# A change to a kernel

A Trainium2 kernel in raw Bass. Each change is traced through the code before it is run; then its result is given, and at the end why.

## The inputs

From the reference program:

~~~python
kernel_name = 'mk_conv_attn_hybrid_d2_conv_nchw256_r2_608108'
~~~

The reference program's inputs, by name, type and shape:

~~~text
x: float32 [8, 128, 32, 32]
L0_conv_wq: float32 [16, 128]
L0_conv_bq: float32 [16]
L0_conv_wk: float32 [16, 128]
L0_conv_bk: float32 [16]
L0_conv_wv: float32 [128, 128]
L0_conv_bv: float32 [128]
L1_attn_g_in_w: float32 [384, 128]
L1_attn_g_in_b: float32 [384]
L1_attn_g_out_w: float32 [128, 128]
L1_attn_g_out_b: float32 [128]
L1_attn_t_in_w: float32 [384, 128]
L1_attn_t_in_b: float32 [384]
L1_attn_t_out_w: float32 [128, 128]
L1_attn_t_out_b: float32 [128]
L1_attn_fus_w1: float32 [256, 256]
L1_attn_fus_b1: float32 [256]
L1_attn_fus_w2: float32 [128, 256]
L1_attn_fus_b2: float32 [128]
L1_attn_ffn_w1: float32 [256, 128]
L1_attn_ffn_b1: float32 [256]
L1_attn_ffn_w2: float32 [128, 256]
L1_attn_ffn_b2: float32 [128]
L1_attn_gn_g: float32 [128]
L1_attn_gn_b: float32 [128]
L1_attn_fn_g: float32 [128]
L1_attn_fn_b: float32 [128]
L1_ffn_gate_w: float32 [128, 8]
L1_ffn_gate_b: float32 [8]
L1_ffn_w1: float32 [8, 128, 512]
L1_ffn_b1: float32 [8, 512]
L1_ffn_w2: float32 [8, 512, 128]
L1_ffn_b2: float32 [8, 128]
~~~

## The kernel

This version passes the check below. Parts that the changes do not touch are left out, as marked.

~~~python
from contextlib import ExitStack
import numpy as np
import concourse.bass as bass
from concourse import mybir
F32 = mybir.dt.float32
BF16 = mybir.dt.bfloat16
U32 = mybir.dt.uint32
ALU = mybir.AluOpType
ACT = mybir.ActivationFunctionType
AX = mybir.AxisListType
P = 128
B = 8
N = 1024
C = 128
NT = N // P
HT = NT // 2
HN = N // 2
D = 16
HEADS = C // D
QH = 4
# ... lines 21 to 30 left out
KROWS = TERMS * D
KM = KROWS + 3
GROUPS = 2 * NT
TILES = GROUPS * QH
E = 8
# ... lines 36 to 39 left out
ROW = C + 4
# ... lines 41 to 46 left out
NORM_STEPS = HT + 3
# ... lines 48 to 50 left out
HEAD_USES = (
    [("x_tokens", h) for h in range(2)] + [("conv_qk", h) for h in range(2)]
    + [("conv_v", h) for h in range(2)] + [("conv_max", t) for t in range(2 * NT)] + [("conv_guard",)]
    + [u for h in range(2) for u in
# ... lines 55 to 61 stand in the diff
HEAD_TURNS = [(len(HEAD_USES) + 1) // 2, len(HEAD_USES) // 2]
TAIL_USES = (
    [("o_tokens", q, h) for q in range(QUADS) for h in range(2)]
    + [("o_channels", w, h) for w in range(2) for h in range(2)]
    + [("fuse1", m, h) for h in range(2) for m in range(2)] + [("fuse2", h) for h in range(2)]
    + [("x1_channels", h) for h in range(2)]
    + [("ffn1", m, h) for h in range(2) for m in range(2)] + [("ffn2", h) for h in range(2)]
    + [("n2_channels", h) for h in range(2)] + [("logits",), ("ranks",)]
# ... lines 70 to 96 stand in the diff
    for n in range(TILES):
        while has_next and done < TILES and n >= 8 and done < (n - 8) * TILES / 48:
            s.append((ahead, ("max_tile", next_quad, done)))
            done += 1
        s.append((0, ("score_tile", quad, n)))
        if n % QH == QH - 1 and n >= QH:
            s.append((0, ("pv_group", quad, n // QH - 1)))
            if n // QH - 1 == NT - 1:
                s.append((0, ("o_copy", quad, 0)))
    if has_next:
# ... lines 107 to 143 stand in the diff
    x_b = x.rearrange("b c h w -> b c (h w)")
    out_b = out.rearrange("b c h w -> b c (h w)")
    parts_d = nc.dram_tensor("parts_d", [B, 3, 3, C, N], BF16).ap()
# ... lines 147 to 152 stand in the diff
    with ctx:
        def sb(name, shape, dt=F32):
            return ctx.enter_context(nc.sbuf_tensor(name, shape, dt))
        def sem(name):
            return ctx.enter_context(nc.semaphore(name))
        bank = [ctx.enter_context(nc.psum_tensor(f"bank{i}", [P, HN], F32)) for i in range(8)]
# ... lines 159 to 162 left out
        tail_ps = bank[7]
# ... lines 164 to 172 left out
        gT = sb("gT", [P, 3, C])
# ... lines 174 to 194 left out
        t_tok = sb("t_tok", [P, NT, C])
        a_tok = sb("a_tok", [P, NT, C])
        a_cm = sb("a_cm", [P, N])
# ... lines 198 to 226 left out
        t_old = sb("t_old", [P, NT, C])
        a_old = sb("a_old", [P, NT, C])
# ... lines 229 to 232 left out
        x1 = sb("x1", [P, NT, C])
        stats2 = sb("stats2", [P, HT, 6])
        mv2 = sb("mv2", [P, HT, 3])
        rstd2 = sb("rstd2", [P, HT])
        rows = sb("rows", [P, NT, ROW])
# ... lines 238 to 269 left out
        weights_filled = sem("weights_filled")
# ... lines 271 to 277 stand in the diff
        split_out = sem("split_out")
# ... lines 279 to 285 left out
        a_made = sem("a_made")
# ... lines 287 to 303 left out
        tail_full = sem("tail_full")
        tail_free = sem("tail_free")
        hid_made = sem("hid_made")
        bias_added = sem("bias_added")
        norm2_step = sem("norm2_step")
        norm2_rstd = sem("norm2_rstd")
        u_normed = sem("u_normed")
# ... lines 311 to 313 left out
        t2_made = sem("t2_made")
        t2_out = sem("t2_out")
        n2_made = sem("n2_made")
# ... lines 317 to 341 left out
        def after(eng, s, count):
            if not isinstance(count, int) or count > 0:
                eng.wait_ge(s, count)
        def head_fill(pe, b, use):
            k = HEAD_BANK[use]
            after(pe, head_free[k], b * HEAD_TURNS[k] + HEAD_TURN[use])
            return head_ps[k], head_full[k]
        def head_read(eng, b, use):
            k = HEAD_BANK[use]
            after(eng, head_full[k], b * HEAD_TURNS[k] + HEAD_TURN[use] + 1)
            return head_ps[k], head_free[k]
        def head_done(eng, b, *uses):
            for use in uses:
                k = HEAD_BANK[use]
                after(eng, head_free[k], b * HEAD_TURNS[k] + HEAD_TURN[use] + 1)
# ... lines 357 to 363 stand in the diff
            def take(order, i):
                for ahead, (name, *args) in order:
# ... lines 366 to 375 stand in the diff
        NAT = [("cqk", None, 2 * D), ("cv", wv, P)]
# ... lines 377 to 400 left out
        def _(sp):
# ... lines 402 to 425 left out
            for dst, src in loads:
                sp.dma_start(dst, src).then_inc(weights_in, 16)
# ... lines 428 to 431 left out
            for e in range(E * CT // NT):
                sp.dma_start(rows_d[e * NT * P:(e + 1) * NT * P, :].rearrange("(t p) r -> p t r", p=P),
                             rows[:, :, :]).then_inc(scratch_zeroed, 16)
            def load_x(b):
                if not (isinstance(b, int) and b == 0):
# ... lines 437 to 448 stand in the diff
                sp.dma_start(parts_d[b, w].rearrange("s c n -> c s n")[0:rows_], parts[0:rows_, :, :])\
# ... lines 450 to 456 stand in the diff
                      .then_inc(cstacks_in, 16)
                    sp.dma_start(ck_stack[D * r:D * r + D, :], parts_d[b, 0, K_PART[r], D:2 * D, :])\
                      .then_inc(cstacks_in, 16)
            def conv_guard(b):
                head_done(sp, b, ("conv_guard",))
                for s in range(3):
                    dst = cq_stack[KROWS + s:KROWS + s + 1, :].rearrange("a (t p) -> a t p", p=P)
                    sp.dma_start(dst, cneg_rows[s * NT:s * NT + NT, :]).then_inc(cguard_in, 16)
            def local_qkv(b, i):
# ... lines 466 to 469 left out
            def global_stacks(b, quad):
# ... lines 471 to 474 left out
                for r in range(TERMS):
                    for w, st, part in ((1, q_stack[quad], Q_PART[r]), (2, k_stack[quad], K_PART[r])):
                        src = parts_d[b, w, part].rearrange("(h d) n -> d h n", d=D)
                        sp.dma_start(st[D * r:D * r + D, :, :], src[:, quad * QH:(quad + 1) * QH, :])\
                          .then_inc(gstacks_in[quad], 16)
            def guard(b, quad):
                after(sp, max_free, b * 2 * (TILES + 1) + (quad + 1) * (TILES + 1))
# ... lines 482 to 488 stand in the diff
                    after(sp, out_, (b + 1) * HT * 32)
                after(sp, scratch_zeroed, SCRATCH_LOADS * 16)
                win = bass.AP(kv_d, (b * (N + 2 * PAD) + 2 * g * P) * 2 * C,
                              [[2 * C, P], [P * 2 * C, 2], [1, WIN * 2 * C]])
                sp.dma_start(kv_win[:, :, :, :].rearrange("p i w c -> p i (w c)"), win).then_inc(kv_in, 16)
                sp.dma_start(ql_tok[:, :, :],
                             ql_d[b, 2 * g * P:(2 * g + 2) * P, :].rearrange("(i p) c -> p i c", p=P))\
                  .then_inc(kv_in, 16)
            def norm_t2(b, h):
                if h == 1:
# ... lines 499 to 507 stand in the diff
                sp.wait_ge(ext_full, e * 3)
# ... lines 509 to 528 left out
        def _(pool):
# ... lines 530 to 567 left out
            pool.memset(stats[:, 0, 0:1], 0.0).then_inc(consts_made, 1)
# ... lines 569 to 581 stand in the diff
                for i in range(2):
# ... lines 583 to 588 stand in the diff
                        lprod[:, i, :, :].rearrange("p w (h d) -> p w h d", d=LD),
# ... lines 590 to 602 stand in the diff
                after(pool, affine_step, b * 6 + h * 1 + 1)
                pool.tensor_tensor(x1[:, t, :], x1[:, t, :], wide(BC["gn_b"]), ALU.add).then_inc(x1_made, 1)
                after(pool, x1_made, b * 2 + h + 1)
# ... lines 606 to 612 stand in the diff
                after(pool, affine_step, b * 6 + 2 + 2 * h + 1)
# ... lines 614 to 621 stand in the diff
                for i in range(NT):
# ... lines 623 to 630 stand in the diff
                    if i * P % HN == 0:
                        pool.wait_ge(t2_out, B * 16)
                        pool.wait_ge(ey_made[c], nth)
                    pool.indirect_dma_start(t2_d, bass.IndirectOffsetOnAxis(ap=token_e[:, i:i + 1], axis=0),
                                            y_e[:, i, :], None, bounds_check=last_token, oob_is_err=False,
                                            compute_op=ALU.add).then_inc(ey_out, 16)
        @block.tensor
        def _(pe):
            mm = nc.tensor.matmul
# ... lines 640 to 691 left out
            def conv_pv(b, i):
# ... lines 693 to 697 left out
                for j in range(NT):
                    last = mm(ps[:, 0:C + 1], cprob[:, j, (i % HT) * P:(i % HT + 1) * P], cv_tok[:, j, :],
                              start=(j == 0), stop=(j == NT - 1))
                last.then_inc(full, 1)
            def a_channels(b, h):
                ps, full = head_fill(pe, b, ("a_channels", h))
                after(pe, a_made, b * 2 + h + 1)
                for i in range(HT):
                    last = turn(ps[:, i * P:(i + 1) * P], a_tok[:, HT * h + i, :])
                last.then_inc(full, 1)
            def global_qk(b, w, h):
                ps, full = head_fill(pe, b, ("global_qk", w, h))
                head_done(pe, b, ("a_channels", h))
                mm(ps[:, :], gT[:, w, :], a_cm[:, h * HN:(h + 1) * HN], start=True, stop=True).then_inc(full, 1)
            def local_qkv(b, i):
# ... lines 713 to 723 stand in the diff
            def max_tile(b, quad, n):
# ... lines 725 to 730 left out
            def guard(b, quad):
# ... lines 732 to 735 left out
            def score_tile(b, quad, n):
# ... lines 737 to 742 left out
                half, j = g // NT, g % NT
                mm(score_ps[n % 2][:, :], k_stack[quad][0:KM, h, j * P:(j + 1) * P],
                   q_stack[quad][0:KM, h, half * HN:(half + 1) * HN], start=True, stop=True).then_inc(score_full, 1)
            def pv_group(b, quad, g):
                half, j = g // NT, g % NT
                after(pe, exp_made, b * 2 * TILES + quad * TILES + g * QH + QH)
# ... lines 749 to 755 stand in the diff
                last.then_inc(pv_made, 1)
            def o_tokens(b, quad, h):
                tail_fill_at(b, ("o_tokens", quad, h))
                after(pe, o_copied, b * 4 + quad * 2 + h + 1)
                for i in range(HT):
                    last = turn(tail_ps[:, i * P:(i + 1) * P], o_raw[:, quad, h, i * P:(i + 1) * P])
                last.then_inc(tail_full, 1)
            def tail_fill_at(b, use):
                after(pe, tail_free, tail_count(b, use))
            def o_channels(b, w, h):
                tail_fill_at(b, ("o_channels", w, h))
                if w == 1 and h == 0:
                    after(pe, ol_made, (b + 1) * 4)
                for i in range(HT):
                    t = HT * h + i
                    src = og_tok[:, t, :, :, :].rearrange("p q h d -> p (q h d)") if w == 0 else ol_tok[:, t, :]
                    last = turn(tail_ps[:, i * P:(i + 1) * P], src)
                last.then_inc(tail_full, 1)
            def fuse1(b, m, h):
                tail_fill_at(b, ("fuse1", m, h))
                for k, w in enumerate((fgT, flT)):
                    last = mm(tail_ps[:, :], w[:, m * C:(m + 1) * C], y_cm[:, k, h * HN:(h + 1) * HN],
                              start=(k == 0), stop=(k == 1))
                last.then_inc(tail_full, 1)
# ... lines 780 to 808 left out
            def logits(b):
                tail_fill_at(b, ("logits",))
                for i in range(NT):
                    last = mm(tail_ps[:, i * E:(i + 1) * E], y_cm[:, 1, i * P:(i + 1) * P], gate[:, :],
                              start=True, stop=True)
                last.then_inc(tail_full, 1)
            def ranks(b):
# ... lines 816 to 819 left out
                mm(tail_ps[:, NT * E:2 * NT * E], ones[:, :], oh, start=True, stop=True).then_inc(tail_full, 1)
            walk(pe, dict(x_tokens=x_tokens, conv_qk=conv_qk, conv_v=conv_v, conv_max=conv_max,
                          conv_guard=conv_guard, conv_exp=conv_exp, conv_pv=conv_pv, a_channels=a_channels,
                          global_qk=global_qk, local_qkv=local_qkv, global_v=global_v, max_tile=max_tile,
# ... lines 824 to 830 stand in the diff
                    if c != 1:
                        pe.wait_ge(ext_free, e * 3 + c // 2)
                    for i in range(n // P):
                        last = turn(bank[c % 2][:, i * P:(i + 1) * P], rows_e[:, lo // P + i, 0:C])
                    last.then_inc(ext_full, 1)
# ... lines 836 to 849 left out
                for c, (lo, n) in enumerate(XT_CHUNKS):
# ... lines 851 to 854 left out
                    for i in range(n // P):
                        for f in range(FC):
                            last = mm(bank[6 + c % 2][:, i * C:(i + 1) * C], hid_e[f][:, lo + i * P:lo + (i + 1) * P],
# ... lines 858 to 860 left out
            with pe.Fori(0, B) as b:
                for k in range(2):
                    pe.wait_ge(fin_in[k], b * 16 + 16)
                    pe.wait_ge(fin_made[k], b)
                    for i in range(HT):
                        last = turn(bank[k][:, i * P:(i + 1) * P], fin_tok[k][:, i, :])
                    last.then_inc(fin_full[k], 1)
        @block.scalar
        def _(act):
            def to(dst, src, **kw):
                return nc.scalar.activation(dst, src, ACT.Identity if kw else ACT.Copy, **kw)
            act.wait_ge(weights_used, len(NAT) + 5)
# ... lines 873 to 879 stand in the diff
                ps, free = head_read(act, b, use)
# ... lines 881 to 884 left out
                to(split_x[0:rows_, n], ps[0:rows_, :], bias=bias, scale=scale)\
                    .then_inc(free, 1)
            def conv_qk(b, h):
                split_load(b, ("conv_qk", h), 0, h, 2 * D, cols[0:2 * D, COL["conv"]:COL["conv"] + 1], 1.0)
            def global_qk(b, w, h):
# ... lines 890 to 893 left out
            def conv_guard(b):
                ps, free = head_read(act, b, ("conv_guard",))
                after(act, cguard_in, b * 48)
                to(cneg_rows[:, :], ps[:, :].bitcast(BF16)[0:3 * NT, 0:P]).then_inc(free, 1)
            def conv_exp(b, h, j):
                ps, free = head_read(act, b, ("conv_exp", h, j))
# ... lines 900 to 903 left out
                nc.scalar.activation(cprob[:, j, :], ps[:, :], ACT.Exp).then_inc(free, 1)
# ... lines 905 to 911 stand in the diff
                g, h = n // QH, n % QH
                if h == 0 and not (isinstance(b, int) and b == 0 and quad == 0 and g < 2):
                    after(act, pv_made, b * 2 * GROUPS + quad * GROUPS + g - 1)
                nc.scalar.activation(prob[:, g % 2, h, :], score_ps[n % 2][:, :], ACT.Exp).then_inc(exp_made, 1)
            def o_copy(b, quad, h):
                after(act, pv_made, b * 2 * GROUPS + quad * GROUPS + (h + 1) * NT)
# ... lines 918 to 924 stand in the diff
            def tail_wait(b, use):
                after(act, tail_full, tail_count(b, use) + 1)
            def o_channels(b, w, h):
                tail_wait(b, ("o_channels", w, h))
                to(y_cm[:, w, h * HN:(h + 1) * HN], tail_ps[:, :]).then_inc(tail_free, 1)
            def silu(b, use, count, bias):
                tail_wait(b, use)
# ... lines 932 to 934 left out
                to(half_t[:, :], tail_ps[:, :], bias=bias, scale=0.5).then_inc(tail_free, 1)
            def fuse1(b, m, h):
                silu(b, ("fuse1", m, h), 2 * h + m, hcols[:, 1 + m:2 + m])
            def ffn1(b, m, h):
                silu(b, ("ffn1", m, h), 4 + 2 * h + m, hcols[:, 3 + m:4 + m])
            def x1_channels(b, h):
                tail_wait(b, ("x1_channels", h))
                to(y_cm[:, 0, h * HN:(h + 1) * HN], tail_ps[:, :]).then_inc(tail_free, 1)
            def n2_channels(b, h):
                tail_wait(b, ("n2_channels", h))
                to(y_cm[:, 1, h * HN:(h + 1) * HN], tail_ps[:, :]).then_inc(tail_free, 1)
            def ranks(b):
                after(act, route_step, b * ROUTE_STEPS + 2)
# ... lines 948 to 954 stand in the diff
                to(b1_e[:, :], b1c[:, bass.ds(e * FC, FC)]).then_inc(eb1_made, 1)
                for c, (lo, n) in enumerate(XT_CHUNKS):
# ... lines 957 to 975 left out
        def _(dve):
# ... lines 977 to 1037 left out
            def statistics(src, st, mv_, step, n):
                for i in range(HT):
                    v.bn_stats(st[:, i, :], src[:, i, :]).then_inc(step, 1)
                after(dve, step, n + HT)
                v.tensor_tensor(mv_[:, :, 0], st[:, :, 1], st[:, :, 4], ALU.add)
                v.tensor_tensor(mv_[:, :, 2], st[:, :, 1], st[:, :, 4], ALU.subtract)
                v.tensor_tensor(mv_[:, :, 1], st[:, :, 2], st[:, :, 5], ALU.add).then_inc(step, 1)
                after(dve, step, n + HT + 1)
                v.tensor_scalar(mv_[:, :, 0], mv_[:, :, 0], 0.5, None, ALU.mult)
                v.tensor_scalar(mv_[:, :, 1], mv_[:, :, 1], 1.0 / C, EPS, ALU.mult, ALU.add)
                v.tensor_tensor(mv_[:, :, 2], mv_[:, :, 2], mv_[:, :, 2], ALU.mult).then_inc(step, 1)
                after(dve, step, n + HT + 2)
                v.scalar_tensor_tensor(mv_[:, :, 1], mv_[:, :, 2], 0.25, mv_[:, :, 1], ALU.mult, ALU.add)\
                    .then_inc(step, 1)
            def normalise(dst, src, mv_, rstd_):
                for i in range(HT):
# ... lines 1054 to 1067 stand in the diff
                ps, free = head_read(dve, b, ("local_qkv", i))
                if not (isinstance(b, int) and b == 0 and i < 2):
                    after(dve, lqkv_out[i % 2], b * HT * 32 + i // 2 * 32)
                v.tensor_tensor(lqkv[:, i % 2, :], ps[:, 0:3 * C],
# ... lines 1072 to 1084 stand in the diff
                v.tensor_reduce(gmax[:, h, i, j:j + 1], max_ps[max_bank(quad, n)][:, :], AX.X, ALU.max)\
                    .then_inc(max_free, 1)
            def guard(b, quad):
# ... lines 1088 to 1098 left out
            def tail_wait(b, use):
                after(dve, tail_full, tail_count(b, use) + 1)
            def o_tokens(b, quad, h):
                tail_wait(b, ("o_tokens", quad, h))
                ps = tail_ps[:, :].rearrange("p (t h c) -> p t h c", h=QH, c=CG)
                n = b * 4 + quad * 2 + h
                v.reciprocal(grecip[:, :, :], ps[:, :, :, D]).then_inc(grecip_made, 1)
                after(dve, grecip_made, n + 1)
# ... lines 1107 to 1113 stand in the diff
                                lprod[:, :, :, :].rearrange("p i w (h d) -> p (i w h) d", d=LD), AX.X, ALU.add)\
                    .then_inc(local_step, 1)
                after(dve, local_step, n + 1)
                v.tensor_tensor(ls[:, :, :, :], ls[:, :, :, :], lmask[:, 2 * g:2 * g + 2, :, :], ALU.add)\
                    .then_inc(local_step, 1)
                after(dve, local_step, n + 2)
                v.tensor_reduce(lmx[:, :, :], ls[:, :, :, :].rearrange("p i w h -> p i h w"), AX.X, ALU.max)\
                    .then_inc(local_step, 1)
# ... lines 1122 to 1127 stand in the diff
                after(dve, local_step, n + 5)
                v.reciprocal(lsum[:, :, :], lsum[:, :, :]).then_inc(local_step, 1)
# ... lines 1130 to 1135 stand in the diff
                v.tensor_reduce(ol_tok[:, 2 * g:2 * g + 2, :],
                                lprod[:, :, :, :].rearrange("p i w c -> p i c w"), AX.X, ALU.add).then_inc(ol_made, 1)
            def silu(b, use, m, h):
                tail_done(dve, b, use)
                v.scalar_tensor_tensor(hid[:, m, h * HN:(h + 1) * HN], tanh_t[:, :], 1.0, half_t[:, :],
                                       ALU.add, ALU.mult).then_inc(hid_made, 1)
            def fuse1(b, m, h):
                silu(b, ("fuse1", m, h), m, h)
            def ffn1(b, m, h):
                silu(b, ("ffn1", m, h), m, h)
            def residual(b, use, h):
                tail_wait(b, use)
                t = slice(HT * h, HT * h + HT)
                v.tensor_tensor(x1[:, t, :], tail_ps[:, :].rearrange("p (t c) -> p t c", c=C), a_old[:, t, :],
                                ALU.add).then_inc(tail_free, 1)
            def fuse2(b, h):
# ... lines 1152 to 1154 left out
                residual(b, ("fuse2", h), h)
            def ffn2(b, h):
                after(dve, x1_bias, b * 2 + h + 1)
# ... lines 1158 to 1188 stand in the diff
                k = [0]
# ... lines 1190 to 1193 left out
                v.tensor_tensor(lg[:, :, :], tail_ps[:, 0:NT * E].rearrange("p (t e) -> p t e", e=E),
                                gate_bc[:, None, :].to_broadcast([P, NT, E]), ALU.add)\
                    .then_inc(tail_free, 1)
# ... lines 1197 to 1206 left out
            def ranks(b):
# ... lines 1208 to 1218 left out
                tail_wait(b, ("ranks",))
# ... lines 1220 to 1224 left out
                v.tensor_copy(cum[:, 0, :], cum[:, NT, :]).then_inc(tail_free, 1)
                step(v.tensor_tensor(cand[:, :, :], cand[:, :, :], onehot[:, :, :], ALU.mult))
                step(v.tensor_reduce(rank[:, :], cand[:, :, :], AX.X, ALU.add))
                step(v.tensor_scalar(over[:, :], rank[:, :], float(CAP), STEP_UP, ALU.is_gt, ALU.mult))
                step(v.scalar_tensor_tensor(rank[:, :], idx[:, :], float(CAP), rank[:, :], ALU.mult, ALU.add))
# ... lines 1230 to 1238 stand in the diff
                dve.wait_ge(ey_out, e * CT * 16)
# ... lines 1240 to 1243 left out
                for c, (lo, n) in enumerate(XT_CHUNKS):
# ... lines 1245 to 1247 left out
                    v.tensor_tensor(y, bank[6 + c % 2][:, 0:n].rearrange("p (t c) -> p t c", c=C),
                                    b2_e[:, 0:1, :].to_broadcast([P, nt, C]), ALU.add).then_inc(ey_free, 1)
# ... lines 1250 to 1273 left out
def kernel(**inputs):
# ... lines 1275 to 1280 left out
    for name in _INS:
        a = _np.ascontiguousarray(inputs[name])
        arrays[f"in_{name}_dram"] = a
        args.append(nc.dram_tensor(f"in_{name}_dram", a.shape, _mybir.dt.from_np(a.dtype), kind="ExternalInput").ap())
    for i, (shape, dtype) in enumerate(_OUTS):
        dt = _mybir.dt.from_np(_np.dtype(dtype))
        args.append(nc.dram_tensor(f"out_{i}_dram", shape, dt, kind="ExternalOutput").ap())
# ... lines 1288 to 1290 left out
~~~

## The check

Each version is built for the chip and then run in the instruction-level simulator with its race detector on. The run must end, and the outputs must be finite and agree with the reference within bounds. A version can fail by a data race, a semaphore race, a deadlock, NaN or inf, wrong values, a read of memory that it has not written, or a refusal by the build. The simulator fills memory that was never written with NaN and refuses most reads of bytes that still belong to an earlier tile.

## Change 1, to the kernel above

~~~diff
--- before.py
+++ after.py
@@ -55,7 +55,7 @@
        [("conv_exp", h, j) for j in range(NT)] + [("conv_pv", i) for i in range(HT * h, HT * h + HT)]]
     + [("a_channels", h) for h in range(2)]
     + [("global_qk", w, h) for w in range(2) for h in range(2)]
-    + [("local_qkv", i) for i in range(NT)] + [("global_v", h) for h in range(2)]
+    + [("local_qkv", i) for i in range(NT)]
 )
 HEAD_BANK = {u: n % 2 for n, u in enumerate(HEAD_USES)}
 HEAD_TURN = {u: n // 2 for n, u in enumerate(HEAD_USES)}
@@ -70,27 +70,38 @@
 )
 TAIL_TURN = {u: n for n, u in enumerate(TAIL_USES)}
 TAIL_TURNS = len(TAIL_USES)
-def head_steps():
-    s = [("load_x",), ("hand_over",), ("x_tokens", 0), ("x_tokens", 1), ("conv_qk", 0), ("conv_qk", 1)]
-    s += [("split", 0), ("conv_stacks",), ("conv_v", 0), ("conv_v", 1)]
-    s += [("conv_max", t) for t in range(2 * NT)] + [("conv_guard",)]
+def head_a_steps():
+    s = [("x_tokens", 0), ("x_tokens", 1), ("conv_qk", 0), ("conv_qk", 1), ("split", 0), ("conv_stacks",)]
+    s += [("conv_v", 0), ("conv_v", 1), 20]
+    return s + [("conv_max", t) for t in range(2 * NT)] + [3, ("conv_guard",)]
+def head_b_steps():
+    s = []
     for h in range(2):
-        s += [("conv_exp", h, j) for j in range(NT)]
+        s += [("conv_exp", h, j) for j in range(NT)] + [1]
         s += [("conv_pv", i) for i in range(HT * h, HT * h + HT)]
-    s += [("norm_t", 0), ("norm_t", 1), ("a_channels", 0), ("a_channels", 1)]
+        s += [("stats_t", h), 2, ("norm_t", h)]
+    s += [("keep",), 3, ("a_channels", 0), ("a_channels", 1), 2]
     for w in range(2):
         s += [("global_qk", w, 0), ("global_qk", w, 1), ("split", 1 + w)]
-    s += [("local_qkv", i) for i in range(NT)]
+        s += [("local_qkv", i) for i in range(HT * w, HT * w + HT)]
     return s
-def tail_steps():
+def local_steps():
+    s = []
+    for g in range(NT // 2):
+        s += [("local_dot", g), 5, ("local_max", g), 1, ("local_sum", g), 5, ("local_out", g)]
+    return s
+def tail_a_steps():
     s = [("o_tokens", q, h) for q in range(QUADS) for h in range(2)]
-    s += [("o_channels", w, h) for w in range(2) for h in range(2)]
-    s += [("fuse1", m, h) for h in range(2) for m in range(2)] + [("fuse2", 0), ("fuse2", 1)]
-    s += [("norm_u", 0), ("norm_u", 1), ("x1_channels", 0), ("x1_channels", 1)]
-    s += [("ffn1", m, h) for h in range(2) for m in range(2)] + [("ffn2", 0), ("ffn2", 1)]
-    s += [("norm_v", 0), ("norm_v", 1), ("norm_t2", 0), ("norm_t2", 1), ("n2_channels", 0), ("n2_channels", 1)]
-    s += [("logits",), ("ranks",), ("route",)]
-    return s
+    return s + [("o_channels", w, h) for w in range(2) for h in range(2)]
+def tail_b_steps():
+    s = [("recall",)]
+    s += [("fuse1", m, h) for h in range(2) for m in range(2)] + [1, ("fuse2", 0), ("fuse2", 1)]
+    s += [("stats_u", 0), 2, ("norm_u", 0), ("stats_u", 1), 2, ("norm_u", 1), 6]
+    s += [("x1_channels", 0), 4, ("x1_channels", 1)]
+    s += [("ffn1", m, h) for h in range(2) for m in range(2)] + [1, ("ffn2", 0), ("ffn2", 1)]
+    s += [("stats_v", 0), 2, ("norm_v", 0), ("stats_v", 1), 2, ("norm_v", 1), 8]
+    s += [("stats_t2", 0), 2, ("norm_t2", 0), 4, ("stats_t2", 1), 2, ("norm_t2", 1), 2]
+    return s + [("n2_channels", 0), ("n2_channels", 1), 2, ("logits",), 4, ("ranks",), 4, ("route",)]
 def quad_steps(quad, next_quad, has_next):
     s, done = [], 0
     ahead = 1 if next_quad == 0 else 0
@@ -107,37 +118,56 @@
         s.append((ahead, ("guard", next_quad)))
     s += [(0, ("pv_group", quad, GROUPS - 1)), (0, ("o_copy", quad, 1))]
     return s
-def merge(main, filler):
+def weave(main, *chains):
+    placed = []
+    for c, (ahead, first, last, chain) in enumerate(chains):
+        steps = sum(not isinstance(x, int) for x in chain)
+        room = max(0.0, last - first - sum(x for x in chain if isinstance(x, int)))
+        at = float(first)
+        for x in chain:
+            if isinstance(x, int):
+                at += x
+            else:
+                placed.append((at, c, (ahead, x)))
+                at += room / steps
+    placed.sort(key=lambda x: x[0])
     out, k = [], 0
     for n, step in enumerate(main):
-        while k < len(filler) and k * len(main) <= n * len(filler):
-            out.append(filler[k])
+        while k < len(placed) and placed[k][0] <= n:
+            out.append(placed[k][2])
             k += 1
         out.append(step)
-    return out + filler[k:]
+    return out + [x for _, _, x in placed[k:]]
+def plain(chain, ahead=0):
+    return [(ahead, x) for x in chain if not isinstance(x, int)]
 def first_steps():
-    s = head_steps() + [("global_stacks", 0), ("global_stacks", 1), ("global_v", 0), ("global_v", 1)]
-    s += [("max_tile", 0, t) for t in range(TILES)] + [("guard", 0)]
-    return [(0, x) for x in s]
-def iteration_steps(has_tail, has_head):
-    tail = [(-1, x) for x in tail_steps()] if has_tail else []
-    head = [(1, x) for x in head_steps()] if has_head else []
-    local = [(0, ("local", g)) for g in range(NT // 2)]
+    s = plain([("load_x",)] + head_a_steps()) + plain([("load_x",)], 1) + plain(head_b_steps())
+    s += plain([("global_stacks", 0), ("global_stacks", 1), ("global_v", 0), ("global_v", 1)])
+    main = plain([("max_tile", 0, t) for t in range(TILES)] + [("guard", 0)])
+    return s + weave(main, (1, 0, TILES, head_a_steps()))
+def iteration_steps(has_tail, has_a, has_b):
     seg0 = quad_steps(0, 1, True)
-    seg1 = quad_steps(1, 0, has_head)
-    filler = tail + head
-    n = tail.index((-1, ("o_channels", 1, 1))) + 1 if has_tail else 0
-    out = merge(seg0, filler[:n] + merge(filler[n:], local))
-    if has_head:
+    seg1 = quad_steps(1, 0, has_b)
+    chains = [(0, 14, len(seg0), local_steps())]
+    if has_tail:
+        chains.append((-1, 0, 10, tail_a_steps()))
+    if has_b:
+        chains.append((1, 0, len(seg0), head_b_steps()))
+    out = plain([("load_x",)], 2) if has_a else []
+    out += weave(seg0, *chains)
+    if has_b:
         out += [(1, ("global_stacks", 0))]
-    out += seg1
-    if has_head:
+    chains = []
+    if has_tail:
+        chains.append((-1, 0, len(seg1), tail_b_steps()))
+    if has_a:
+        chains.append((2, 0, len(seg1), head_a_steps()))
+    out += weave(seg1, *chains)
+    if has_b:
         out += [(1, ("global_stacks", 1)), (1, ("global_v", 0)), (1, ("global_v", 1))]
-    else:
-        out += [(1, ("hand_over",))]
     return out
 def last_steps():
-    return [(0, x) for x in tail_steps()]
+    return plain(tail_a_steps() + tail_b_steps())
 def hybrid_kernel(nc, x, wq, bq, wk, bk, wv, bv, g_in_w, g_in_b, g_out_w, g_out_b, t_in_w, t_in_b, t_out_w,
                   t_out_b, fus_w1, fus_b1, fus_w2, fus_b2, ffn_w1, ffn_b1, ffn_w2, ffn_b2, gn_g, gn_b, fn_g,
                   fn_b, gate_w, gate_b, w1, b1, w2, b2, out):
@@ -147,6 +177,7 @@
     kv_d = nc.dram_tensor("kv_d", [B, N + 2 * PAD, 2 * C], F32)
     kv_a = kv_d.ap()
     ql_d = nc.dram_tensor("ql_d", [B, N, C], F32).ap()
+    kept_d = nc.dram_tensor("kept_d", [B, 2, P, NT, C], F32).ap()
     t2_d = nc.dram_tensor("t2_d", [B * N, C], F32).ap()
     rows_d = nc.dram_tensor("rows_d", [E * CAP, ROW], F32).ap()
     ctx = ExitStack()
@@ -271,7 +302,8 @@
         weights_used = sem("weights_used")
         scratch_zeroed = sem("scratch_zeroed")
         x_in = sem("x_in")
-        handed = sem("handed")
+        kept = sem("kept")
+        recalled = sem("recalled")
         head_full = [sem(f"head_full{k}") for k in range(2)]
         head_free = [sem(f"head_free{k}") for k in range(2)]
         split_step = sem("split_step")
@@ -357,7 +389,10 @@
         def tail_done(eng, b, use):
             after(eng, tail_free, tail_count(b, use) + 1)
         def tail_count(b, use):
-            return b * TAIL_TURNS + TAIL_TURN[use]
+            if use[0] == "global_v":
+                return (0 if isinstance(b, int) and b == 0 else (b - 1) * (TAIL_TURNS + 2) + 2) + use[1]
+            last = isinstance(b, int) and b == B - 1
+            return b * (TAIL_TURNS + 2) + (2 if last else 4) + TAIL_TURN[use]
         def max_bank(quad, n):
             return (quad * (TILES + 1) + n) % 2
         def walk(eng, steps):
@@ -366,10 +401,11 @@
                     if name in steps:
                         steps[name](i + ahead if ahead else i, *args)
             take(first_steps(), 0)
-            take(iteration_steps(False, True), 0)
-            with eng.Fori(1, B - 1) as i:
-                take(iteration_steps(True, True), i)
-            take(iteration_steps(True, False), B - 1)
+            take(iteration_steps(False, True, True), 0)
+            with eng.Fori(1, B - 2) as i:
+                take(iteration_steps(True, True, True), i)
+            take(iteration_steps(True, False, True), B - 2)
+            take(iteration_steps(True, False, False), B - 1)
             take(last_steps(), B - 1)
         BIAS_ROWS = ["conv", "gq", "gk", "go", "to", "fus0", "fus1", "ffn0", "ffn1"]
         COL = {n: i for i, n in enumerate(BIAS_ROWS)}
@@ -437,12 +473,14 @@
                     k = HEAD_BANK["conv_v", 1]
                     after(sp, head_full[k], (b - 1) * HEAD_TURNS[k] + HEAD_TURN["conv_v", 1] + 1)
                 sp.dma_start(x_cm[:, :], x_b[b]).then_inc(x_in, 16)
-            def hand_over(b):
-                if isinstance(b, int) and b == 0:
-                    return
-                after(sp, a_made, b * 2)
-                sp.dma_start(t_old[:, :, :], t_tok[:, :, :]).then_inc(handed, 16)
-                sp.dma_start(a_old[:, :, :], a_tok[:, :, :]).then_inc(handed, 16)
+            def keep(b):
+                after(sp, a_made, (b + 1) * 2)
+                sp.dma_start(kept_d[b, 0], t_tok[:, :, :]).then_inc(kept, 16)
+                sp.dma_start(kept_d[b, 1], a_tok[:, :, :]).then_inc(kept, 16)
+            def recall(b):
+                after(sp, kept, (b + 1) * 32)
+                sp.dma_start(t_old[:, :, :], kept_d[b, 0]).then_inc(recalled, 16)
+                sp.dma_start(a_old[:, :, :], kept_d[b, 1]).then_inc(recalled, 16)
             def split(b, w):
                 rows_ = 2 * D if w == 0 else C
                 after(sp, split_step, b * 9 + 3 * w + 3)
@@ -450,7 +488,7 @@
                   .then_inc(split_out, 16)
             def conv_stacks(b):
                 if not (isinstance(b, int) and b == 0):
-                    head_done(sp, b - 1, ("conv_exp", 1, NT - 2), ("conv_exp", 1, NT - 1))
+                    head_read(sp, b - 1, ("conv_exp", 1, NT - 1))
                 after(sp, split_out, b * 48 + 16)
                 for r in range(TERMS):
                     sp.dma_start(cq_stack[D * r:D * r + D, :], parts_d[b, 0, Q_PART[r], 0:D, :])\
@@ -482,7 +520,7 @@
                 for s in range(3):
                     dst = q_stack[quad][KROWS + s:KROWS + s + 1, :, :].rearrange("a h (t p) -> a (h t) p", p=P)
                     sp.dma_start(dst, gneg_rows[s * QH * NT:(s + 1) * QH * NT, :]).then_inc(guard_in[quad], 16)
-            def local(b, g):
+            def local_dot(b, g):
                 if not (isinstance(b, int) and b == 0 and g == 0):
                     after(sp, lpv_made, b * 4 + g)
                 for out_ in lqkv_out:
@@ -499,9 +537,9 @@
                     after(sp, t2_made, (b + 1) * 2)
                     sp.dma_start(t2_d.rearrange("(b t p) c -> b p t c", t=NT, p=P)[b], x1[:, :, :])\
                         .then_inc(t2_out, 16)
-            walk(sp, dict(load_x=load_x, hand_over=hand_over, split=split, conv_stacks=conv_stacks,
+            walk(sp, dict(load_x=load_x, keep=keep, recall=recall, split=split, conv_stacks=conv_stacks,
                           conv_guard=conv_guard, local_qkv=local_qkv, global_stacks=global_stacks, guard=guard,
-                          local=local, norm_t2=norm_t2))
+                          local_dot=local_dot, norm_t2=norm_t2))
             sp.wait_ge(rows_out, B * NT * 16)
             rows_v = rows_d.rearrange("(e t p) r -> e p t r", t=CT, p=P)
             with sp.Fori(0, E) as e:
@@ -569,13 +607,19 @@
             def rms(b, in_, out_, step_sem, step, made_sem):
                 after(pool, step_sem, step)
                 pool.tensor_tensor(out_, in_, half_pow[:, 0:HT], ALU.pow).then_inc(made_sem, 1)
-            def norm_t(b, h):
+            def stats_t(b, h):
                 rms(b, mv[:, :, 1], rstd[:, :], norm_step, b * 2 * NORM_STEPS + (h + 1) * NORM_STEPS, norm_rstd)
-            def norm2(b, k):
+            def tail_rms(b, k):
                 rms(b, mv2[:, :, 1], rstd2[:, :], norm2_step, b * 6 * NORM_STEPS + (k + 1) * NORM_STEPS, norm2_rstd)
             def wide(i, n=HT):
                 return (bc[:, i, :] if isinstance(i, int) else i)[:, None, :].to_broadcast([P, n, C])
-            def local(b, g):
+            def stats_u(b, h):
+                tail_rms(b, h)
+            def stats_v(b, h):
+                tail_rms(b, 2 + h)
+            def stats_t2(b, h):
+                tail_rms(b, 4 + h)
+            def local_dot(b, g):
                 after(pool, kv_in, b * 128 + 32 * (g + 1))
                 if not (isinstance(b, int) and b == 0 and g == 0):
                     after(pool, ol_made, b * 4 + g)
@@ -583,6 +627,7 @@
                     m = pool.tensor_tensor(lprod[:, i, :, :], ql_tok[:, i, None, :].to_broadcast([P, WIN, C]),
                                            kv_win[:, i, :, 0:C], ALU.mult)
                 m.then_inc(lprod_made, 1)
+            def local_sum(b, g):
                 after(pool, local_step, b * 28 + 7 * g + 7)
                 for i in range(2):
                     m = pool.tensor_tensor(
@@ -590,13 +635,12 @@
                         ls[:, i, :, :, None].to_broadcast([P, WIN, LH, LD]),
                         kv_win[:, i, :, C:2 * C].rearrange("p w (h d) -> p w h d", d=LD), ALU.mult)
                 m.then_inc(lpv_made, 1)
-            def o_channels(b, w, h):
-                if w == 0 and h == 0:
-                    after(pool, handed, (b + 1) * 32)
+            def fuse1(b, m, h):
+                if m == 0 and h == 0:
+                    after(pool, recalled, (b + 1) * 32)
                     pool.tensor_tensor(a_old[:, :, :], a_old[:, :, :], wide(BC["fus_b2"], NT), ALU.add)\
                         .then_inc(bias_added, 1)
             def norm_u(b, h):
-                norm2(b, h)
                 t = slice(HT * h, HT * h + HT)
                 after(pool, u_normed, b * 4 + h + 1)
                 pool.tensor_tensor(x1[:, t, :], x1[:, t, :], wide(BC["gn_g"]), ALU.mult).then_inc(affine_step, 1)
@@ -606,7 +650,6 @@
                 tail_done(pool, b, ("fuse2", 1))
                 pool.tensor_tensor(a_old[:, t, :], x1[:, t, :], wide(BC["ffn_b2"]), ALU.add).then_inc(x1_bias, 1)
             def norm_v(b, h):
-                norm2(b, 2 + h)
                 t = slice(HT * h, HT * h + HT)
                 after(pool, u_normed, b * 4 + 2 + h + 1)
                 pool.tensor_tensor(x1[:, t, :], x1[:, t, :], wide(BC["fn_g"]), ALU.mult).then_inc(affine_step, 1)
@@ -614,8 +657,6 @@
                 pool.tensor_tensor(x1[:, t, :], x1[:, t, :], wide(fnb_bc[:, :]), ALU.add).then_inc(affine_step, 1)
                 after(pool, affine_step, b * 6 + 2 + 2 * h + 2)
                 pool.tensor_tensor(x1[:, t, :], x1[:, t, :], t_old[:, t, :], ALU.add).then_inc(t2_made, 1)
-            def norm_t2(b, h):
-                norm2(b, 4 + h)
             def route(b):
                 pool.wait_ge(scratch_zeroed, SCRATCH_LOADS * 16)
                 after(pool, routed, b + 1)
@@ -623,8 +664,8 @@
                     pool.indirect_dma_start(rows_d, bass.IndirectOffsetOnAxis(ap=slot[:, i:i + 1], axis=0),
                                             rows[:, i, :], None, bounds_check=last_slot, oob_is_err=False)\
                         .then_inc(rows_out, 16)
-            walk(pool, dict(norm_t=norm_t, local=local, o_channels=o_channels, norm_u=norm_u, norm_v=norm_v,
-                            norm_t2=norm_t2, route=route))
+            walk(pool, dict(stats_t=stats_t, local_dot=local_dot, local_sum=local_sum, fuse1=fuse1, stats_u=stats_u,
+                            norm_u=norm_u, stats_v=stats_v, norm_v=norm_v, stats_t2=stats_t2, route=route))
             with pool.Fori(1, E + 1) as nth:
                 for i in range(CT):
                     c = i * P // HN
@@ -713,11 +754,11 @@
                 ps, full = head_fill(pe, b, ("local_qkv", i))
                 mm(ps[:, 0:3 * C], a_cm[:, i * P:(i + 1) * P], lT[:, :], start=True, stop=True).then_inc(full, 1)
             def global_v(b, h):
-                ps, full = head_fill(pe, b, ("global_v", h))
+                tail_fill_at(b, ("global_v", h))
                 for i in range(HT):
-                    last = mm(ps[:, i * C:(i + 1) * C], a_cm[:, (HT * h + i) * P:(HT * h + i + 1) * P], gT[:, 2, :],
-                              start=True, stop=True)
-                last.then_inc(full, 1)
+                    last = mm(tail_ps[:, i * C:(i + 1) * C], a_cm[:, (HT * h + i) * P:(HT * h + i + 1) * P],
+                              gT[:, 2, :], start=True, stop=True)
+                last.then_inc(tail_full, 1)
             def max_fill(b, quad, n):
                 if not (isinstance(b, int) and b == 0 and quad == 0 and n < 2):
                     after(pe, max_free, b * 2 * (TILES + 1) + quad * (TILES + 1) + n - 1)
@@ -749,7 +790,7 @@
                 if j == 0:
                     after(pe, o_copied, b * 4 + quad * 2 + half)
                 if quad == 0 and g == 0:
-                    head_done(pe, b, ("global_v", 0), ("global_v", 1))
+                    tail_done(pe, b, ("global_v", 1))
                 for h in range(QH):
                     last = mm(o_ps[CG * h:CG * (h + 1), :], v_tok[:, j, quad * QH + h, :], prob[:, g % 2, h, :],
                               start=(j == 0), stop=(j == NT - 1))
@@ -824,7 +865,7 @@
                           guard=guard, score_tile=score_tile, pv_group=pv_group, o_tokens=o_tokens,
                           o_channels=o_channels, fuse1=fuse1, fuse2=fuse2, x1_channels=x1_channels, ffn1=ffn1,
                           ffn2=ffn2, n2_channels=n2_channels, logits=logits, ranks=ranks))
-            after(pe, tail_free, B * TAIL_TURNS)
+            after(pe, tail_free, B * (TAIL_TURNS + 2))
             with pe.Fori(0, E) as e:
                 pe.wait_ge(erows_in, e * 16 + 16)
                 for c, (lo, n) in enumerate(XT_CHUNKS):
@@ -873,7 +914,7 @@
             def x_tokens(b, h):
                 ps, free = head_read(act, b, ("x_tokens", h))
                 if h == 0 and not (isinstance(b, int) and b == 0):
-                    after(act, handed, b * 32)
+                    after(act, kept, b * 32)
                 to(t_tok[:, HT * h:HT * h + HT, :], ps[:, :].rearrange("p (t c) -> p t c", c=C))\
                     .then_inc(free, 1)
             def split_load(b, use, w, h, rows_, bias, scale):
@@ -905,7 +946,7 @@
             def a_channels(b, h):
                 ps, free = head_read(act, b, ("a_channels", h))
                 if h == 0 and not (isinstance(b, int) and b == 0):
-                    head_done(act, b - 1, ("global_v", 0), ("global_v", 1))
+                    tail_done(act, b - 1, ("global_v", 1))
                 to(a_cm[:, h * HN:(h + 1) * HN], ps[:, :]).then_inc(free, 1)
             def score_tile(b, quad, n):
                 after(act, score_full, b * 2 * TILES + quad * TILES + n + 1)
@@ -918,7 +959,7 @@
                 if not (isinstance(b, int) and b == 0):
                     tail_done(act, b - 1, ("o_tokens", quad, h))
                 to(o_raw[:, quad, h, :], o_ps[:, :]).then_inc(o_copied, 1)
-            def local(b, g):
+            def local_max(b, g):
                 after(act, local_step, b * 28 + 7 * g + 4)
                 nc.scalar.activation(ls[:, :, :, :], ls[:, :, :, :], ACT.Exp, scale=float(1.0 / np.sqrt(LD)))\
                     .then_inc(lexp_made, 1)
@@ -948,7 +989,7 @@
                 nc.scalar.activation(lge[:, :, :], lg[:, :, :], ACT.Exp).then_inc(lexpert, 1)
             walk(act, dict(x_tokens=x_tokens, conv_qk=conv_qk, conv_guard=conv_guard, conv_exp=conv_exp,
                            a_channels=a_channels, global_qk=global_qk, score_tile=score_tile, o_copy=o_copy,
-                           local=local, o_channels=o_channels, fuse1=fuse1, x1_channels=x1_channels, ffn1=ffn1,
+                           local_max=local_max, o_channels=o_channels, fuse1=fuse1, x1_channels=x1_channels, ffn1=ffn1,
                            n2_channels=n2_channels, ranks=ranks))
             with act.Fori(0, E) as e:
                 act.wait_ge(eh_free, e * FC * 3)
@@ -1054,14 +1095,16 @@
                     last = v.tensor_scalar(dst[:, i, 0:C], src[:, i, :], mv_[:, i, 0:1], rstd_[:, i:i + 1],
                                            ALU.subtract, ALU.mult)
                 return last
-            def norm_t(b, h):
+            def stats_t(b, h):
                 t = slice(HT * h, HT * h + HT)
                 head_done(dve, b, ("conv_pv", HT * h + HT - 2), ("conv_pv", HT * h + HT - 1))
-                if h == 0:
-                    after(dve, handed, b * 32)
                 if h == 1 or not (isinstance(b, int) and b == 0):
                     after(dve, a_made, b * 2 + h)
                 statistics(t_tok[:, t, :], stats, mv, norm_step, b * 2 * NORM_STEPS + h * NORM_STEPS)
+            def norm_t(b, h):
+                t = slice(HT * h, HT * h + HT)
+                if h == 0:
+                    after(dve, kept, b * 32)
                 after(dve, norm_rstd, b * 2 + h + 1)
                 normalise(a_tok[:, t, :], t_tok[:, t, :], mv, rstd).then_inc(a_made, 1)
             def local_qkv(b, i):
@@ -1072,13 +1115,13 @@
                                 bc[:, BC["lq"]:BC["lv"] + 1, :].rearrange("p a c -> p (a c)"), ALU.add)\
                     .then_inc(free, 1)
             def global_v(b, h):
-                ps, free = head_read(dve, b, ("global_v", h))
+                after(dve, tail_full, tail_count(b, ("global_v", h)) + 1)
                 if h == 0:
                     after(dve, pv_made, b * 2 * GROUPS)
                 v.tensor_tensor(v_tok[:, HT * h:HT * h + HT, :, 0:D],
-                                ps[:, :].rearrange("p (t h d) -> p t h d", h=HEADS, d=D),
+                                tail_ps[:, :].rearrange("p (t h d) -> p t h d", h=HEADS, d=D),
                                 bc[:, BC["gv"], :].rearrange("p (h d) -> p h d", d=D)[:, None, :, :]
-                                .to_broadcast([P, HT, HEADS, D]), ALU.add).then_inc(free, 1)
+                                .to_broadcast([P, HT, HEADS, D]), ALU.add).then_inc(tail_free, 1)
             def max_tile(b, quad, n):
                 after(dve, max_full, b * 2 * (TILES + 1) + quad * (TILES + 1) + n + 1)
                 h, i, j = n // (2 * NT), n // 2 % NT, n % 2
@@ -1107,7 +1150,7 @@
                 v.tensor_tensor(og_tok[:, HT * h:HT * h + HT, quad, :, :], ps[:, :, :, 0:D],
                                 grecip[:, :, :, None].to_broadcast([P, HT, QH, D]), ALU.mult)\
                     .then_inc(tail_free, 1)
-            def local(b, g):
+            def local_max(b, g):
                 n = b * 28 + 7 * g
                 after(dve, lprod_made, b * 4 + g + 1)
                 v.tensor_reduce(ls[:, :, :, :].rearrange("p i w h -> p (i w h)"),
@@ -1122,6 +1165,8 @@
                 after(dve, local_step, n + 3)
                 v.tensor_tensor(ls[:, :, :, :], ls[:, :, :, :], lmx[:, :, None, :].to_broadcast([P, 2, WIN, LH]),
                                 ALU.subtract).then_inc(local_step, 1)
+            def local_sum(b, g):
+                n = b * 28 + 7 * g
                 after(dve, lexp_made, b * 4 + g + 1)
                 v.tensor_reduce(lsum[:, :, :], ls[:, :, :, :].rearrange("p i w h -> p i h w"), AX.X, ALU.add)\
                     .then_inc(local_step, 1)
@@ -1130,6 +1175,7 @@
                 after(dve, local_step, n + 6)
                 v.tensor_tensor(ls[:, :, :, :], ls[:, :, :, :], lsum[:, :, None, :].to_broadcast([P, 2, WIN, LH]),
                                 ALU.mult).then_inc(local_step, 1)
+            def local_out(b, g):
                 after(dve, lpv_made, b * 4 + g + 1)
                 if g == 0 and not (isinstance(b, int) and b == 0):
                     after(dve, tail_full, tail_count(b - 1, ("o_channels", 1, 1)) + 1)
@@ -1158,31 +1204,36 @@
                 if h == 0:
                     after(dve, x1_bias, b * 2 + 2)
                 residual(b, ("ffn2", h), h)
-            def norm2(b, k, src, dst):
-                n = b * 6 * NORM_STEPS + k * NORM_STEPS
-                statistics(src, stats2, mv2, norm2_step, n)
+            def tail_statistics(b, k, src):
+                statistics(src, stats2, mv2, norm2_step, b * 6 * NORM_STEPS + k * NORM_STEPS)
+            def tail_normalise(b, k, src, dst):
                 after(dve, norm2_rstd, b * 6 + k + 1)
                 return normalise(dst, src, mv2, rstd2)
-            def norm_u(b, h):
-                t = slice(HT * h, HT * h + HT)
+            def half(h):
+                return slice(HT * h, HT * h + HT)
+            def stats_u(b, h):
                 if not (isinstance(b, int) and b == 0 and h == 0):
                     after(dve, n2_made if h == 0 else u_normed, b * 2 if h == 0 else b * 4 + 1)
                 tail_done(dve, b, ("fuse2", h))
-                norm2(b, h, x1[:, t, :], x1[:, t, :]).then_inc(u_normed, 1)
-            def norm_v(b, h):
-                t = slice(HT * h, HT * h + HT)
+                tail_statistics(b, h, x1[:, half(h), :])
+            def norm_u(b, h):
+                tail_normalise(b, h, x1[:, half(h), :], x1[:, half(h), :]).then_inc(u_normed, 1)
+            def stats_v(b, h):
                 after(dve, u_normed, b * 4 + 2 + h)
                 tail_done(dve, b, ("ffn2", h))
-                norm2(b, 2 + h, x1[:, t, :], x1[:, t, :]).then_inc(u_normed, 1)
+                tail_statistics(b, 2 + h, x1[:, half(h), :])
+            def norm_v(b, h):
+                tail_normalise(b, 2 + h, x1[:, half(h), :], x1[:, half(h), :]).then_inc(u_normed, 1)
+            def stats_t2(b, h):
+                after(dve, u_normed if h == 0 else n2_made, b * 4 + 4 if h == 0 else b * 2 + 1)
+                after(dve, t2_made, b * 2 + h + 1)
+                tail_statistics(b, 4 + h, x1[:, half(h), :])
             def norm_t2(b, h):
-                t = slice(HT * h, HT * h + HT)
-                after(dve, u_normed if h == 0 else n2_made, b * 4 + 4 if h == 0 else b * 2 + 1)
                 if h == 0 and not (isinstance(b, int) and b == 0):
                     after(dve, rows_out, b * NT * 16)
                 if h == 0 and isinstance(b, int) and b == 0:
                     after(dve, scratch_zeroed, SCRATCH_LOADS * 16)
-                after(dve, t2_made, b * 2 + h + 1)
-                norm2(b, 4 + h, x1[:, t, :], rows[:, t, :]).then_inc(n2_made, 1)
+                tail_normalise(b, 4 + h, x1[:, half(h), :], rows[:, half(h), :]).then_inc(n2_made, 1)
             def logits(b):
                 tail_wait(b, ("logits",))
                 n = b * ROUTE_STEPS
@@ -1230,9 +1281,11 @@
                 v.scalar_tensor_tensor(slot[:, :], rank[:, :], -1.0, over[:, :], ALU.add, ALU.add).then_inc(routed, 1)
                 assert k[0] == ROUTE_STEPS, k[0]
             walk(dve, dict(split=split, conv_v=conv_v, conv_max=conv_max, conv_guard=conv_guard, conv_pv=conv_pv,
-                           norm_t=norm_t, local_qkv=local_qkv, global_v=global_v, max_tile=max_tile, guard=guard,
-                           o_tokens=o_tokens, local=local, fuse1=fuse1, ffn1=ffn1, fuse2=fuse2, ffn2=ffn2,
-                           norm_u=norm_u, norm_v=norm_v, norm_t2=norm_t2, logits=logits, ranks=ranks))
+                           stats_t=stats_t, norm_t=norm_t, local_qkv=local_qkv, global_v=global_v,
+                           max_tile=max_tile, guard=guard, o_tokens=o_tokens, local_max=local_max,
+                           local_sum=local_sum, local_out=local_out, fuse1=fuse1, ffn1=ffn1, fuse2=fuse2,
+                           ffn2=ffn2, stats_u=stats_u, norm_u=norm_u, stats_v=stats_v, norm_v=norm_v,
+                           stats_t2=stats_t2, norm_t2=norm_t2, logits=logits, ranks=ranks))
             with dve.Fori(1, E + 1) as nth:
                 e = nth - 1
                 dve.wait_ge(erows_in, e * 16 + 16)
~~~

### Trace

1. The hunks, in order.
- HEAD_USES loses its two `global_v` entries; HEAD_BANK, HEAD_TURN and HEAD_TURNS are recomputed.
- Step lists: the head is split into a and b parts, the tail into a and b parts, and local into dot/max/sum/out. `local_qkv` moves inside the `w` loop.
- `merge` becomes `weave`, with spacers; iterations now hold stages at ahead -1, 0, 1 and 2.
- `kept_d` in DRAM and semaphores `kept` and `recalled` replace `handed`.
- `tail_count` gets a formula including `global_v`, and `walk` peels B-2.
- SP: `keep` and `recall` replace `hand_over`; `conv_stacks` waits through `head_read`; `local_dot`.
- Pool: the rms steps become stats steps, local is split, and the a_old bias moves to `fuse1`.
- PE: `global_v` writes tail_ps (bank 7); the `pv_group` wait and the final `tail_free` count change.
- ACT: `kept` wait, `tail_done` wait, `local_max`.
- DVE: `stats_t`/`norm_t`, `global_v` from tail_ps, the split local, and the stats_*/norm_* split.

2. Does the new `tail_count` match the issue order on bank 7? Write T for TAIL_TURNS. At the start, `global_v`(0) takes 0 and 1. Iteration 0 issues `global_v`(1): (1-1)(T+2)+2 = 2 and 3. Iteration 1 issues tail(0), at 4 to T+3, then `global_v`(2) at (T+2)+2 = T+4 and T+5. Tail(1) starts at (T+2)+4 = T+6, which follows on. At the end, tail(B-2) ends at (B-1)(T+2)+2, no `global_v` intervenes, and tail(B-1) is an int with offset 2, so it starts exactly there. The total is B(T+2), equal to the PE's final wait. The numbering is consistent.

3. Register cases of `tail_count`. The loop is `Fori(1, B - 2)`, so i runs 1 to 5. Uses at ahead 1 give b-1 = i, at least 1, so the `(b - 1)` form is right: at i=1, `tail_done(act, b - 1, ("global_v", 1))` waits for 0+2+1+1 = 4. In iteration 0, b-1 is the int 0 and the wait is 2. Only ahead 2 reaches B-1 inside the loop, and `head_a_steps` holds no tail-bank use.

4. `keep`/`recall`. `keep` waits `a_made` at (b+1)*2, which both DVE normalise steps of b raise. `recall` waits `kept` at (b+1)*32, covering both stores, so the DRAM reads come after the full increments. ACT's next write of t_tok waits `kept` b*32 and DVE's a_tok write waits the same. In the first pass both counts are 0 for b=0, and `after` skips them. Nothing goes unwritten here.

5. Head ring, new list. NT=8, HT=4. The uses are x_tokens 0-1, conv_qk 2-3, conv_v 4-5, conv_max 6-21, conv_guard 22, then per h eight conv_exp and four conv_pv: 23-46. After them come a_channels 47-48, global_qk 49-52 in the order (0,0), (0,1), (1,0), (1,1), and local_qkv 53-60. That is 61 uses, with HEAD_TURNS [31, 30].

6. Does the step list issue them in that order? `head_a_steps` and the conv part of `head_b_steps` follow it: 0-22, then exp/pv by h. The stats, norm, keep and spacer entries fill no head bank on PE. a_channels follow at 47 and 48.

7. The last loop of `head_b_steps` reads:
`for w in range(2):`
`s += [("global_qk", w, 0), ("global_qk", w, 1), ("split", 1 + w)]`
`s += [("local_qkv", i) for i in range(HT * w, HT * w + HT)]`
The second line sits in the loop body and uses `w`. The issue order is therefore global_qk(0,0), global_qk(0,1), local_qkv 0-3, global_qk(1,0), global_qk(1,1), local_qkv 4-7. By index that is 49, 50, 53, 54, 55, 56, 51, 52, 57-60. HEAD_USES still has `[("global_qk", w, h) for w in range(2) for h in range(2)]` before all of local_qkv. The two orders disagree.

8. Is the disagreement harmless? `head_fill` does `after(pe, head_free[k], b * HEAD_TURNS[k] + HEAD_TURN[use])`. For b=0 and local_qkv 0: index 53, bank 1, turn 26, so PE waits `head_free[1] >= 26`. Bank 1 uses issued so far are the odd indices 1, 3, ..., 49, which is 25 uses, turns 0-24. Each is freed once by its reader, as in `to(a_cm...).then_inc(free, 1)`, so `head_free[1]` can reach 25 at most.

9. Who could supply the 26th increment? The use with turn 25 on bank 1 is index 51, global_qk(1,0). Its matmul stands behind local_qkv 0-3 in PE's own stream. ACT's reader of global_qk(1,0) needs `head_full[1]` at 26, and full also stands at 25. DVE at local_qkv 0 wants `head_full[1] >= 27`. None of these can move, and PE takes its stream in order: the wait holds everything behind it.

10. Might a left-out line raise it further? ACT's `split_load` shows one increment of `free` per use, and the passing ring needs a free total of exactly HEAD_TURNS per batch, or the next batch's `head_fill` numbers would be off. `weave` cannot reorder this either: in `first_steps` the b part is taken by `plain(head_b_steps())` as it stands, and the woven `head_a_steps` for batch 1 come later. The stall is in the first walk, at batch 0, on every schedule.

11. The remaining places, briefly. `conv_stacks` now waits on the full count of conv_exp(1,7) of b-1 through `head_read`. PE completes matmuls in order, so earlier reads of cq_stack and ck_stack are done. `local_out` and the v_tok waits keep their counts. SP's `load_x`(1) before `head_b_steps` waits for the conv_v full of b=0, which comes before the stall. `stats_t`(0,0) writes stats only after conv_pv frees, and `norm_t` waits `norm_rstd`. No earlier fault shows in the batch 0 head before index 53.

12. The tail renumbering and the kept/recalled path hold. The head ring does not: PE waits on `head_free[1] >= 26` with 25 reachable, and the missing increment lies behind that wait. This is certain and is met in the prologue, so the forecast is a deadlock.

Verdict before the run: it deadlocks (chance of passing: 3 in 100).

### Result

The version deadlocked.

~~~text
DeadlockException: Deadlock detected!
simulate(): machine quiescent with 28 timeline(s) still parked — deadlock:
  core 0 I-1034: parked on SemWait { wait: SyncWait { sync_type: semaphore, id: 138, ant_name: Some("kv_in"), wait_mode: sem_ge_imm, wait_value: Some(32), wait_reg: None }, receive_overhead_ns: 35 }
  core 0 I-153: parked on SemWait { wait: SyncWait { sync_type: semaphore, id: 113, ant_name: Some("head_free1"), wait_mode: sem_ge_imm, wait_value: Some(27), wait_reg: None }, receive_overhead_ns: 0 }
  core 0 I-1716: parked on SemWait { wait: SyncWait { sync_type: semaphore, id: 113, ant_name: Some("head_free1"), wait_mode: sem_ge_imm, wait_value: Some(26), wait_reg: None }, receive_overhead_ns: 29 }
[cut]
~~~

## Trying a fix

Steps 7 to 9 found this fault. The message's head_free1 wait of 26 is PE's fill for local_qkv 0; the wait of 27 is likely SP's for its release, and kv_in 32 is Pool's local_dot downstream. HEAD_USES must follow the new issue order.

~~~diff
--- before.py
+++ after.py
@@ -55,6 +55,6 @@
        [("conv_exp", h, j) for j in range(NT)] + [("conv_pv", i) for i in range(HT * h, HT * h + HT)]]
     + [("a_channels", h) for h in range(2)]
-    + [("global_qk", w, h) for w in range(2) for h in range(2)]
-    + [("local_qkv", i) for i in range(NT)]
+    + [u for w in range(2) for u in
+       [("global_qk", w, h) for h in range(2)] + [("local_qkv", i) for i in range(HT * w, HT * w + HT)]]
 )
 HEAD_BANK = {u: n % 2 for n, u in enumerate(HEAD_USES)}
~~~

The table now numbers the uses as PE issues them: local_qkv 0 becomes index 51, bank 1, turn 25, and its fill needs 25 frees, which index 49 completes. The total stays 61, with turns [31, 30], and all waits take their numbers from the table. The stall came in batch 0, so a fault in the kept, recalled or woven steps could still show. Their counts were rechecked at the printed lines; left-out waits are the remaining risk. Chance of passing: 85 in 100.

The patched version passed the check.

The run confirms that numbering the uses in issue order removes the stall; it was not run on a chip. The patch cures the fault, adds no order beyond the ring's own and gives up no part of the change. "all waits take their numbers from the table" holds for the head ring's waits alone: `after(sp, kept, (b + 1) * 32)` does not. Reading the wait of 27 as SP's is a guess at left-out lines.

## Why change 1 failed

The deciding rule comes from the code: `HEAD_TURN = {u: n // 2 for n, u in enumerate(HEAD_USES)}` numbers turns by list position, so on each bank the uses must be issued in the order of the list. In the earlier kernel both lists put every `global_qk` before `local_qkv`.

A chip would hang too: the count cannot be reached, and the Trainium skill's page on debugging hangs names unsatisfiable semaphore waits as a cause (not run).

The trace in hindsight. Steps 7 to 9 decided it, and they hold on a recount from the code: the order mismatch, then the wait that counts an increment standing behind it. The pass of the patched version supports steps 2 and 3 on the `tail_count` numbering, step 4 on `kept` and `recalled`, and step 11 on `conv_stacks`, in the simulator only. Step 10 rested partly on an inference about left-out lines, that each use frees its bank once; the message and the pass agree with it. Step 11 is wrong that "`local_out` and the v_tok waits keep their counts": `local_out` takes its count from the renumbered `tail_count`, and PE's wait for v_tok in `pv_group` is now `tail_done(pe, b, ("global_v", 1))`; the numbering of step 2 covers both. In step 4 it is the `if` in ACT's `x_tokens`, not `after`, that skips ACT's wait for b=0.

To carry over. When a change reorders steps that share a bank ring whose wait counts come from positions in a separate list, write both orders out and compare them use by use. At each difference, compare the count waited for with the increments issued before it.
